# Two fused residual linear layers with per-sample low-rank adapters

A Trainium2 kernel in raw Bass, and a series of changes to it. Each change is traced through the code, then its result is given.

The kernel first combines the two layers' weight matrices, with `eye` added to diagonal blocks, by a block scheme of sums and products over quarters of 512 by 512. Each operand is split into a float32r high part (a scalar-engine or vector-engine copy) and a low remainder (a vector-engine subtraction), and each product step runs three matmuls into a PSUM bank. Blocks of `w1` are turned on the tensor engine by transposes against `eye`, while SBUF buffers are placed by hand through `at`. A loop over eight samples, with the first and last peeled, multiplies each input by the combined blocks and adds the low-rank terms. Every engine has its own instruction stream, and counted semaphores alone order reads behind writes across engines.

## The inputs

The reference program's inputs, by name, type and shape:

~~~text
x: float32 [8, 256, 1024]
itok_B_0_2: int32 [8]
itok_B_0_23: int32 [8]
L0_cond_W: float32 [1024, 1024]
L0_cond_lora_A: float32 [5, 1024, 32]
L0_cond_lora_B_w: float32 [1024, 32]
L1_cond_W: float32 [1024, 1024]
L1_cond_b: float32 [1024]
L1_cond_lora_As: float32 [32, 1024, 16]
L1_cond_lora_Bs: float32 [32, 16, 1024]
~~~

## The kernel

This version passes the check below. Parts that the changes do not touch are left out, as marked.

~~~python
from contextlib import ExitStack
import concourse.bass as bass
from concourse import mybir
F32 = mybir.dt.float32
F32R = mybir.dt.float32r
I32 = mybir.dt.int32
ALU = mybir.AluOpType
COPY = mybir.ActivationFunctionType.Copy
P = 128
LORA0_SCALE = 16 / 32
LORA1_SCALE = 32 / 16
def two_layer_lora_kernel(nc, x, label0, slot1, w0, a0, b0w, w1, bias, a1, b1, out):
    B, S, D = x.shape
    NL, _, R0 = a0.shape
    NS, _, R1 = a1.shape
    KT = D // P
    CH = S
    G1 = B * R1
    H = D // 2
    HK = KT // 2
    GR = P // 32
    assert (S, D, R0, R1, B) == (256, 1024, 32, 16, 8)
    base = (nc.sbuf_base + 31) // 32 * 32
    SLOT = HK * H * 4
    EYE = 23 * SLOT
    INDEX = EYE + P * 4
    B0A1 = INDEX + 256
    U = B0A1 + 1024
    P_HI = U + 3 * S * 4
    P_LO = P_HI + D * 4
    B1_RAW = P_LO + D * 4
    B0_ST = B1_RAW + D * 4
    B0_RAW = B0_ST + 12 * P * 4
    CT = B0_RAW + 12 * R0 * 4
    C = CT + 3 * H * 4
    def at(name, shape, dt, offset):
        size = 4
        for n in shape[1:]:
            size *= n
        assert base + offset + size <= nc.sbuf_usable_end, name
        return nc.alloc_sbuf_tensor_at(name, shape, dt, offset=base + offset)
    def big(name, slot, dt=F32R):
        return at(name, [P, HK, H], dt, slot * SLOT)
    a11, a11_hi, a11_lo = big("a11", 0, F32), big("a11_hi", 1), big("a11_lo", 2)
    b11, b11_hi, b11_lo = big("b11", 3, F32), big("b11_hi", 4), big("b11_lo", 5)
    a12, a12_hi, a12_lo = big("a12", 6, F32), big("a12_hi", 16), big("a12_lo", 17)
# ... lines 47 to 65 left out
    v22_lo, v22_hi = big("v22_lo", 3), big("v22_hi", 1)
    vt1, vt1_lo, vt1_hi = big("vt1", 14, F32), big("vt1_lo", 14), big("vt1_hi", 2)
    vt2, vt2_lo, vt2_hi = big("vt2", 22, F32), big("vt2_lo", 11), big("vt2_hi", 17)
    vt3, vt3_lo, vt3_hi = big("vt3", 19, F32), big("vt3_lo", 19), big("vt3_hi", 16)
    vt4, vt4_lo, vt4_hi = big("vt4", 22, F32), big("vt4_lo", 22), big("vt4_hi", 7)
    raw = at("raw", [P, KT * CH], F32, 5 * SLOT)
    xt = at("xt", [P, 4, HK, P], F32, 10 * SLOT)
    lhs = at("lhs", [P, 16, KT, CH], F32R, 6 * SLOT)
    lhs_lo, lhs_hi = lhs[:, 0, :, :], lhs[:, 15, :, :]
    s_sum = at("s_sum", [P, 4, HK, P], F32, 8 * SLOT)
    s_hi = at("s_hi", [P, 4, HK, P], F32R, 0 * SLOT)
    s_lo = at("s_lo", [P, 4, HK, P], F32R, 18 * SLOT)
    y = at("y", [P, 4, H], F32, 15 * SLOT)
    eye = at("eye", [P, P], F32, EYE)
    index = at("index", [1, 2 * B], I32, INDEX)
    index_f = at("index_f", [1, 2 * B], F32, INDEX + 64)
    index_wrap = at("index_wrap", [1, 2 * B], F32, INDEX + 128)
    index_ok = at("index_ok", [1, 2 * B], I32, INDEX + 192)
    b0a1 = at("b0a1", [P, 64], F32R, B0A1)
    b0a1_parts = at("b0a1_parts", [P, G1], F32R, 4 * SLOT)
    b0a1_all = at("b0a1_all", [R0, G1], F32, B0A1 + 64 * 4)
    b0_st = at("b0_st", [P, 12, P], F32R, B0_ST)
    b0_raw = at("b0_raw", [P, 12, R0], F32, B0_RAW)
    a1_raw = at("a1_raw", [P, KT, B, R1], F32, CT)
    a1_st = at("a1_st", [P, KT, 2, G1], F32R, C)
    a1_hi, a1_lo = a1_st[:, :, 0, :], a1_st[:, :, 1, :]
    a1d_hi = at("a1d_hi", [P, HK, G1], F32R, B1_RAW)
    a1d = at("a1d", [P, HK, G1], F32, B1_RAW + HK * G1 * 4)
    a1d_lo = at("a1d_lo", [P, HK, G1], F32R, B1_RAW + HK * G1 * 4)
    ct = at("ct", [G1, D], F32, CT)
    q_part = at("q_part", [R0, H], F32, CT + D * 4)
    q = at("q", [R0, H], F32, U + S * 4)
    c_hi = at("c_hi", [P, KT, G1], F32R, C)
    c_lo = at("c_lo", [P, KT, G1], F32R, C + KT * G1 * 4)
    ac = at("ac", [P, KT, P], F32R, B0_ST)
    a0_raw = at("a0_raw", [P, KT, R0], F32, B0_RAW)
    u_st = at("u_st", [P, S], F32R, U)
    u_sum = at("u_sum", [64, S], F32, U + S * 4)
    hh = at("hh", [64, S], F32R, B1_RAW)
    e_st = at("e_st", [P, S], F32R, 4 * SLOT + G1 * 4)
    e_raw = at("e_raw", [P, H], F32, P_LO)
    e_p = at("e_p", [P, H], F32R, P_LO + H * 4)
    e_hi = at("e_hi", [P, H], F32R, B0_ST + KT * P * 4)
    bias_mask = at("bias_mask", [P, 1], F32, B0A1 + 768)
    low_mask = at("low_mask", [P, 1], F32, B0A1 + 800)
    u_part = at("u_part", [64, S], F32, U + 2 * S * 4)
    p_hi = at("p_hi", [P, D], F32R, P_HI)
    b1_raw = at("b1_raw", [P, D], F32, B1_RAW)
    m1_sum = at("m1_sum", [P, H], F32, CT)
    u2_sum = at("u2_sum", [P, H], F32, CT + H * 4)
    z_sum = at("z_sum", [P, H], F32, CT + 2 * H * 4)
    with ExitStack() as ctx:
        bank = [ctx.enter_context(nc.psum_tensor(f"bank{n}", [P, 512], F32)) for n in range(8)]
        def sem(name):
            return ctx.enter_context(nc.semaphore(name))
        index_in = sem("index_in")
        n11_in = [sem(f"n11_in{j}") for j in range(HK)]
        n21_in = [sem(f"n21_in{j}") for j in range(HK)]
        n22_in = [sem(f"n22_in{j}") for j in range(2)]
        n12_in = [sem(f"n12_in{j}") for j in range(2)]
        a11_in = [sem(f"a11_in{j}") for j in range(HK)]
        a12_in = [sem(f"a12_in{j}") for j in range(HK)]
        a22_in = [sem(f"a22_in{j}") for j in range(2)]
# ... lines 129 to 145 left out
        w1_made, w1_hi_made, w1_lo_made = sem("w1_made"), sem("w1_hi_made"), sem("w1_lo_made")
        w0_hi_made, w0_lo_made = sem("w0_hi_made"), sem("w0_lo_made")
        t_hi_made, t_lo_made = sem("t_hi_made"), sem("t_lo_made")
        T3_AT, T2_AT, T1_AT, T4_AT = 0, 2, 4, 6
# ... lines 150 to 172 left out
        u_most_made, u_sum_made = sem("u_most_made"), sem("u_sum_made")
        corr_done, h_made, u_hi_made, u_lo_made = sem("corr_done"), sem("h_made"), sem("u_hi_made"), sem("u_lo_made")
        e_st_made, m2_done = sem("e_st_made"), sem("m2_done")
        u0_hi_made, u0_lo_made = sem("u0_hi_made"), sem("u0_lo_made")
# ... lines 177 to 182 left out
        BANK_A, BANK_B, BANK_C, BANK_D, BANK_E, U_BANK = bank[:6]
        LOW = bank[0:4]
        HIGH = [bank[5], bank[4], bank[7], bank[6]]
        TURN_BANK = [bank[n] for n in (6, 7, 4, 5, 6, 7, 4, 5, 6, 7, 4, 6, 7, 4, 6, 7)]
        TURNED_THERE = {4: 0, 5: 1, 6: 2, 7: 3, 8: 4, 9: 5, 10: 6, 11: 8, 12: 9, 13: 10, 14: 11, 15: 12}
        Q_BANK = [bank[5], bank[6]]
        C_BANK = [bank[4], bank[5]]
        B0A1_BANK = bank[7]
        HALF_BANK = [bank[6], bank[7]]
        CT_BANK = [bank[4], bank[7]]
        C11, C12, C21, C22 = range(4)
        halves = [slice(0, H), slice(H, D)]
        ROW_TILE = {C11: 0, C12: 0, C21: 1, C22: 1}
        HALF = {C11: 0, C12: 1, C21: 0, C22: 1}
        PAIR = [slice(0, 2), slice(2, 4)]
        sides = [slice(0, H // 2), slice(H // 2, H)]
        def quarter(t, g):
            return t[:, HK * (g % 2):HK * (g % 2) + HK, P * (g // 2):P * (g // 2) + P]
        def last_half(h):
            dst = out[B - 1, :, sides[h]].rearrange("(p odd) i -> odd p i", odd=2)
            return dst[0], y[:, C11, sides[h]]
        def both_parts(k):
            return lhs[:, 0:16:15, k, :]
# ... lines 206 to 209 left out
            def load_a(tile, a, b, j, there):
                sp.dma_start(tile[:, j, :], w0_v[:, b, j, a, :]).then_inc(there, 16)
            def load_n(tile, n, b, j, there):
                sp.dma_start(tile[:, j, :, :], w1_v[:, n, :, b, j, :]).then_inc(there, 16)
# ... lines 214 to 239 left out
            def load_x(b):
                for g in range(GR):
                    src = x[bass.DynSlice(b, 1), :, :].rearrange("o (sl sb) (t i) -> sl (o sb t) i", sl=32, i=P)
                    sp.dma_start(raw[32 * g:32 * g + 32, :].rearrange("p (st r) -> p st r", r=32),
                                 src[:, :, 32 * g:32 * g + 32]).then_inc(x_in, 16)
            def load_a0(b):
                lab = sp.value_load(index_ok[0:1, bass.DynSlice(b, 1)], min_val=0, max_val=NL - 1)
                src = a0[bass.DynSlice(lab, 1), :, :].rearrange("o (t p) k -> p (o t) k", p=P)
                sp.dma_start(a0_raw[:, :, :], src).then_inc(a0_in, 16)
# ... lines 249 to 278 left out
            def next_x(b):
                sp.wait_ge(xt_made, 4 * b + 8)
                load_x(b + 2)
# ... lines 282 to 301 left out
        def _(pool):
            def tt(out_ap, one, other, op, made):
                nc.gpsimd.tensor_tensor(out_ap, one, other, op).then_inc(made, 1)
            nc.gpsimd.memset(eye[:, :], 0.0).then_inc(eye_steps, 1)
            pool.wait_ge(eye_steps, 1)
            nc.gpsimd.affine_select(out=eye[:, :], in_=eye[:, :], compare_op=ALU.not_equal, fill=1.0, base=0,
                                    pattern=[[-1, P]], channel_multiplier=1).then_inc(eye_steps, 1)
            pool.wait_ge(eye_steps, 2)
            def add_eye_n(tile, j, made):
                tt(tile[:, j, j, :], tile[:, j, j, :], eye[:, :], ALU.add, made)
            def add_eye_a(tile, j, made):
                part = tile[:, j, P * j:P * j + P]
                tt(part, part, eye[:, :], ALU.add, made)
# ... lines 315 to 325 left out
            pool.wait_ge(zeroed, 1)
            nc.gpsimd.memset(u_st[32:64, :].bitcast(F32), 0.0).then_inc(zeroed, 1)
            pool.wait_ge(zeroed, 2)
            nc.gpsimd.memset(e_raw[:, :], 0.0).then_inc(zeroed, 1)
# ... lines 330 to 332 left out
            for j in range(HK):
                pool.wait_ge(a22_in[j // 2], 32)
                add_eye_a(a22, j, w0_eyed)
            nc.gpsimd.memset(bias_mask[:, :], -1.0).then_inc(eye_steps, 1)
            nc.gpsimd.memset(low_mask[:, :], 0.0).then_inc(eye_steps, 1)
            pool.wait_ge(eye_steps, 4)
            nc.gpsimd.affine_select(out=low_mask[:, :], in_=low_mask[:, :], compare_op=ALU.is_ge, fill=-1.0,
# ... lines 340 to 350 left out
            def adapter_columns(b):
                cols = bass.DynSlice(b * R1, R1)
                for at_col in (R0, R0 + R1):
                    nc.gpsimd.tensor_copy(ac[:, :, at_col:at_col + R1],
                                          c_hi[:, :, cols].bitcast(F32)).then_inc(ac_c_made, 1)
                    nc.gpsimd.tensor_copy(ac[:, :, 64 + at_col:64 + at_col + R1],
                                          c_lo[:, :, cols].bitcast(F32)).then_inc(ac_c_made, 1)
            def b0a1_columns(b):
                part = b0a1_parts[:, bass.DynSlice(b * R1, R1)]
                for at_col in (R0, R0 + R1):
                    nc.gpsimd.tensor_copy(b0a1[:, at_col:at_col + R1], part.bitcast(F32)).then_inc(ac_c_made, 1)
            pool.wait_ge(c_lo_made, 2)
            adapter_columns(0)
            pool.wait_ge(v_done, M4 + HK)
            nc.gpsimd.memset(b0a1_parts[:, :].bitcast(F32), 0.0).then_inc(zeroed, 1)
            nc.gpsimd.memset(b0a1[:, :].bitcast(F32), 0.0).then_inc(zeroed, 1)
            nc.gpsimd.memset(e_st[:, :].bitcast(F32), 1.0).then_inc(zeroed, 1)
            pool.wait_ge(zeroed, 7)
# ... lines 369 to 371 left out
            def batch(b):
                pool.wait_ge(u_done, b + 1)
                adapter_columns(b + 1)
                pool.wait_ge(corr_done, b + 1)
                b0a1_columns(b + 1)
            batch(0)
# ... lines 378 to 380 left out
        def _(act):
            def copy(out_ap, in_ap, made, scale=1.0):
                nc.scalar.activation(out_ap, in_ap, COPY, scale=scale).then_inc(made, 1)
            def high(tile, of, part, made):
                copy(tile[:, part, :], of[:, part, :], made)
            def bank_copy(tile, m, ps, made):
                copy(tile[:, m, :], ps[:, :], made)
            def a11_high(j):
                act.wait_ge(a11_in[j], 16)
                act.wait_ge(w0_eyed, j + 1)
                high(a11_hi, a11, j, w0_hi_made)
            def b11_high(j):
                act.wait_ge(turned, j + 1)
                bank_copy(b11_hi, j, TURN_BANK[j], w1_hi_made)
            def b11_copy(j):
                act.wait_ge(w1_lo_made, j + 1)
                bank_copy(b11, j, TURN_BANK[j], w1_made)
            for j in range(2):
                b11_high(j)
                b11_copy(j)
            act.wait_ge(w0_hi_made, 3)
            for j in range(2, HK):
                a11_high(j)
# ... lines 404 to 406 left out
            def b22_copies(h):
                for j in range(2 * h, 2 * h + 2):
                    act.wait_ge(turned, T22_AT[j] + 1)
                    bank_copy(b22, j, TURN_BANK[T22_AT[j]], w1_made)
            def s3_high(h):
                act.wait_ge(s3_made, h + 1)
                high(s3_hi, s3, PAIR[h], vs_hi_made)
            def t3_high(h):
                act.wait_ge(t3_made, 2 * h + 2)
                high(t3_hi, t3, PAIR[h], t_hi_made)
# ... lines 417 to 450 left out
            def q_half(h):
                act.wait_ge(q_done, h + 1)
                copy(q_part[:, :], Q_BANK[h][64:96, :], q_part_made, LORA0_SCALE)
            def p_high(h):
                act.wait_ge(q_made, h + 1)
                copy(p_hi[0:R0, halves[h]], q[:, :], p_q_made)
                copy(p_hi[64:64 + R0, halves[h]], q[:, :], p_q_made)
# ... lines 458 to 482 left out
            def v11_high(m):
                act.wait_ge(v11_made, m + 1)
                copy(v11_hi[:, m, :], v11[:, m, :], v11_hi_made)
# ... lines 486 to 494 left out
            def a0_high(b):
                act.wait_ge(a0_in, 16 * b + 16)
                copy(ac[:, :, 0:R0], a0_raw[:, :, :], ac_a0h_made)
            def b1_high(b):
                act.wait_ge(b1_in, 96 * b + 96)
                copy(p_hi[32:64, :], b1_raw[96:128, :], b1_hi_made)
                copy(e_hi[:, :], e_raw[:, :], b1_hi_made)
            def a_high(b, g):
                act.wait_ge(xt_made, 4 * b + g + 1)
                copy(quarter(lhs_hi, g), xt[:, g, :, :], a_hi_made[g])
            def s_high(b, j):
                act.wait_ge(s_sum_made, 4 * b + j + 1)
                copy(s_hi[:, j, :, :], s_sum[:, j, :, :], s_hi_made[j])
# ... lines 508 to 539 left out
            act.wait_ge(zeroed, 5)
            copy(b0a1_parts[0:R0, :], b0a1_all[:, :], b0a1_hi_made)
            copy(b0a1_parts[64:64 + R0, :], b0a1_all[:, :], b0a1_hi_made)
            def batch(b, first, final):
                if not first:
# ... lines 545 to 556 left out
                act.wait_ge(u_sum_made, b + 1)
                copy(u_st[0:R0, :], u_sum[0:R0, :], u0_hi_made)
                copy(u_st[96:96 + R0, :], u_sum[0:R0, :], u0_hi_made)
                if not final:
                    a_high(b + 1, 0)
# ... lines 562 to 577 left out
                if not final:
# ... lines 579 to 595 left out
                    s_high(b + 1, 3)
            batch(0, True, False)
            with act.Fori(1, B - 1) as b:
                batch(b, False, False)
            batch(B - 1, False, True)
        @block.vector
        def _(dve):
            def tt(out_ap, one, other, op, made):
                nc.vector.tensor_tensor(out_ap, one, other, op).then_inc(made, 1)
            def low(tile, of, hi, part, made):
                tt(tile[:, part, :], of[:, part, :], hi[:, part, :].bitcast(F32), ALU.subtract, made)
            def adapter_numbers():
                dve.wait_ge(index_in, 32)
                nc.vector.tensor_copy(index_f[:, :], index[:, :]).then_inc(index_steps, 1)
                dve.wait_ge(index_steps, 1)
                for n, (lo, hi) in ((NL, (0, B)), (NS, (B, 2 * B))):
                    last = nc.vector.tensor_scalar(index_wrap[:, lo:hi], index_f[:, lo:hi], 0.0, float(n),
                                                   ALU.is_lt, ALU.mult)
                last.then_inc(index_steps, 1)
                dve.wait_ge(index_steps, 2)
                tt(index_f[:, :], index_f[:, :], index_wrap[:, :], ALU.add, index_steps)
                dve.wait_ge(index_steps, 3)
                for n, (lo, hi) in ((NL, (0, B)), (NS, (B, 2 * B))):
                    last = nc.vector.tensor_scalar(index_ok[:, lo:hi], index_f[:, lo:hi], 0.0, float(n - 1),
                                                   ALU.max, ALU.min)
                last.then_inc(index_steps, 1)
            def b11_low(j):
                dve.wait_ge(w1_hi_made, j + 1)
                tt(b11_lo[:, j, :], TURN_BANK[j][:, :], b11_hi[:, j, :].bitcast(F32), ALU.subtract, w1_lo_made)
            def a11_low(j):
                dve.wait_ge(w0_hi_made, j + 2)
                low(a11_lo, a11, a11_hi, j, w0_lo_made)
            dve.wait_ge(eye_steps, 2)
            dve.wait_ge(n11_in[0], 16)
            tt(n11[:, 0, 0, :], n11[:, 0, 0, :], eye[:, :], ALU.add, n_eyed)
            for j in range(2):
                dve.wait_ge(a11_in[j], 16)
                part = a11[:, j, P * j:P * j + P]
                tt(part, part, eye[:, :], ALU.add, w0_eyed)
                dve.wait_ge(w0_eyed, j + 1)
                for cols in sides if j == 0 else (slice(0, H),):
                    nc.vector.tensor_copy(a11_hi[:, j, cols], a11[:, j, cols]).then_inc(w0_hi_made, 1)
                b11_low(j)
                a11_low(j)
            adapter_numbers()
            for j in range(2, HK):
                a11_low(j)
                b11_low(j)
            def b0_sum():
                dve.wait_ge(b0_in, 16)
                tt(b0_raw[:, KT:12, :], b0_raw[:, 0:HK, :], b0_raw[:, HK:KT, :], ALU.add, b0s_made)
            def b0_low():
                dve.wait_ge(b0s_made, 1)
                dve.wait_ge(b0_hi_made, 1)
                tt(b0_st[:, :, 64:64 + R0], b0_raw[:, :, :], b0_st[:, :, 0:R0].bitcast(F32), ALU.subtract, b0_lo_made)
            def t1_sum(j):
                dve.wait_ge(w1_made, j + 1)
                tt(t1[:, j, :], TURN_BANK[T12_AT[j]][:, :], b11[:, j, :], ALU.subtract, t1_made)
            def t3_sum(j):
                dve.wait_ge(turned, T12_AT[j] + 1)
                dve.wait_ge(w1_made, HK + j + 1)
                tt(t3[:, j, :], TURN_BANK[T12_AT[j]][:, :], b22[:, j, :], ALU.subtract, t3_made)
            def t3_low(h):
                dve.wait_ge(t_hi_made, T3_AT + h + 1)
                low(t3_lo, t3, t3_hi, PAIR[h], t_lo_made)
            def s3_low(h):
                dve.wait_ge(vs_hi_made, S3_AT + h + 1)
                low(s3_lo, s3, s3_hi, PAIR[h], vs_lo_made)
            def v11_low(m):
                dve.wait_ge(v11_hi_made, m + 1)
                low(v11_lo, v11, v11_hi, m, v11_lo_made)
            def q_half(h):
                dve.wait_ge(q_part_made, h + 1)
                if h:
                    dve.wait_ge(p_q_made, 2)
                nc.vector.scalar_tensor_tensor(out=q[:, :], in0=Q_BANK[h][0:R0, :], scalar=LORA0_SCALE,
                                               in1=q_part[:, :], op0=ALU.mult, op1=ALU.add).then_inc(q_made, 1)
            def p_low(h):
                dve.wait_ge(p_q_made, 2 * h + 2)
                tt(p_hi[96:128, halves[h]], q[:, :], p_hi[0:R0, halves[h]].bitcast(F32), ALU.subtract, p_ql_made)
            def s3_sum(h):
                dve.wait_ge(turned, 2 * h + 2)
                dve.wait_ge(w0_eyed, HK)
                dve.wait_ge(a21_in[h], 32)
                tt(s3[:, PAIR[h], :], a21[:, PAIR[h], :], a11[:, PAIR[h], :], ALU.subtract, s3_made)
            def s1_sum(h):
                dve.wait_ge(w0_eyed, HK + 2 * h + 2)
                dve.wait_ge(s3_made, h + 1)
                tt(s1[:, PAIR[h], :], a21[:, PAIR[h], :], a22[:, PAIR[h], :], ALU.add, s1_made)
            def t2_sum(h):
                dve.wait_ge(t1_made, 2 * h + 2)
                tt(t2[:, PAIR[h], :], b22[:, PAIR[h], :], t1[:, PAIR[h], :], ALU.subtract, t2_made)
            def s2_sum(h):
                dve.wait_ge(s1_made, h + 1)
                tt(s2[:, PAIR[h], :], s1[:, PAIR[h], :], a11[:, PAIR[h], :], ALU.subtract, s2_made)
            def t2_low(h):
                dve.wait_ge(t_hi_made, T2_AT + h + 1)
                low(t2_lo, t2, t2_hi, PAIR[h], t_lo_made)
            def s2_low(h):
                dve.wait_ge(vs_hi_made, S2_AT + h + 1)
                low(s2_lo, s2, s2_hi, PAIR[h], vs_lo_made)
            def s1_low(h):
                dve.wait_ge(vs_hi_made, S1_AT + h + 1)
                dve.wait_ge(s2_made, h + 1)
                low(s1_lo, s1, s1_hi, PAIR[h], vs_lo_made)
            def a22_low(h):
                dve.wait_ge(w0_hi_made, 2 * HK + h + 2)
                dve.wait_ge(s1_made, h + 1)
                low(a22_lo, a22, a22_hi, PAIR[h], w0_lo_made)
            def b22_low(h):
                dve.wait_ge(w1_hi_made, 2 * HK + h + 1)
                dve.wait_ge(t2_made, h + 1)
                low(b22_lo, b22, b22_hi, PAIR[h], w1_lo_made)
            def s4_sum(h):
                dve.wait_ge(s2_made, h + 1)
                dve.wait_ge(w0_lo_made, HK + 2 * h + 2)
                tt(s4[:, PAIR[h], :], s2[:, PAIR[h], :], a12[:, PAIR[h], :], ALU.subtract, s4_made)
            def t4_sum(h):
                dve.wait_ge(t2_made, h + 1)
                dve.wait_ge(w1_made, 2 * HK + 2 * h + 2)
                tt(t4[:, PAIR[h], :], b21[:, PAIR[h], :], t2[:, PAIR[h], :], ALU.subtract, t4_made)
# ... lines 717 to 745 left out
            def b21_low(j):
                dve.wait_ge(w1_made, 2 * HK + j + 1)
                tt(b21_lo[:, j, :], TURN_BANK[T21_AT[j]][:, :], b21_hi[:, j, :].bitcast(F32), ALU.subtract, w1_lo_made)
# ... lines 749 to 753 left out
            for j in range(HK):
                dve.wait_ge(w0_hi_made, HK + j + 2)
                low(a12_lo, a12, a12_hi, j, w0_lo_made)
            t4_sum(1)
# ... lines 758 to 769 left out
            nc.vector.scalar_tensor_tensor(out=b0a1_all[:, :], in0=B0A1_BANK[0:R0, 0:G1], scalar=LORA0_SCALE,
                                           in1=q_part[:, 0:G1], op0=ALU.mult, op1=ALU.add).then_inc(b0a1_all_made, 1)
            dve.wait_ge(b0a1_all_made, 1)
            nc.vector.scalar_tensor_tensor(out=b0a1_all[:, :], in0=B0A1_BANK[0:R0, G1:2 * G1], scalar=LORA0_SCALE,
                                           in1=b0a1_all[:, :], op0=ALU.mult, op1=ALU.add).then_inc(b0a1_all_made, 1)
            s1_low(0)
            s1_low(1)
# ... lines 777 to 781 left out
            def t1_low(h):
                dve.wait_ge(t_hi_made, T1_AT + h + 1)
                low(t1_lo, t1, t1_hi, PAIR[h], t_lo_made)
            def t4_low(h):
                dve.wait_ge(t_hi_made, T4_AT + h + 1)
                low(t4_lo, t4, t4_hi, PAIR[h], t_lo_made)
            def v11_sum(m):
                dve.wait_ge(v_done, M2 + m + 1)
                dve.wait_ge(vm1_made, m + 1)
                tt(v11[:, m, :], HIGH[m][:, :], m1[:, m, :], ALU.add, v11_made)
# ... lines 792 to 830 left out
                def total(j, one, other, op):
                    tt(s_sum[:, j, :, :], one, other, op, s_sum_made)
# ... lines 833 to 847 left out
            def a0_low(b):
                dve.wait_ge(ac_a0h_made, b + 1)
                tt(ac[:, :, 64:64 + R0], a0_raw[:, :, :], ac[:, :, 0:R0].bitcast(F32), ALU.subtract, ac_a0l_made)
            def b1_low(b):
                dve.wait_ge(b1_hi_made, 2 * b + 2)
                nc.vector.scalar_tensor_tensor(out=e_p[:, :], in0=e_hi[:, :].bitcast(F32), scalar=bias_mask[:, 0:1],
                                               in1=e_raw[:, :], op0=ALU.mult, op1=ALU.add).then_inc(b1_lo_made, 1)
            def a_low(b, g):
                dve.wait_ge(a_hi_made[g], b + 1)
                tt(quarter(lhs_lo, g), xt[:, g, :, :], quarter(lhs_hi, g).bitcast(F32), ALU.subtract, a_lo_made[g])
            def s_low(b, j):
                dve.wait_ge(s_hi_made[j], b + 1)
                tt(s_lo[:, j, :, :], s_sum[:, j, :, :], s_hi[:, j, :, :].bitcast(F32), ALU.subtract, s_lo_made[j])
            def turn_next(b, quarters):
                for g in quarters:
                    dve.wait_ge(a_lo_made[g], b)
                    turn_x(b, (g,))
# ... lines 865 to 869 left out
            def h_sum(b):
                dve.wait_ge(corr_done, b + 1)
                tt(u_sum[32:64, :], BANK_E[32:64, 0:S], u_sum[32:64, :], ALU.add, h_made)
            def u0_low(b):
                dve.wait_ge(u0_hi_made, 2 * b + 1)
                tt(u_st[64:64 + R0, :], u_sum[0:R0, :], u_st[0:R0, :].bitcast(F32), ALU.subtract, u0_lo_made)
# ... lines 876 to 891 left out
            def v22_vt1(m):
                dve.wait_ge(v22_hi_made, m + 1)
                tt(v22_lo[:, m, :], LOW[m][:, :], v22_hi[:, m, :].bitcast(F32), ALU.subtract, v22_lo_made)
                tt(vt1[:, m, :], LOW[m][:, :], vt2[:, m, :], ALU.subtract, vt1_made)
# ... lines 896 to 915 left out
            def vt4_low(m):
                dve.wait_ge(vt4_hi_made, m + 1)
                dve.wait_ge(vt4_made, m + 1)
                low(vt4_lo, vt4, vt4_hi, m, vt4_lo_made)
            def batch(b, first, final):
# ... lines 921 to 928 left out
                if first:
# ... lines 930 to 933 left out
                    turn_next(b + 1, range(1, 3))
                else:
                    dve.wait_ge(u_lo_made, b)
                    u_total(b)
# ... lines 938 to 946 left out
                def z_second():
                    dve.wait_ge(m7_done, b + 1)
                    dve.wait_ge(z_made, b + 1)
                    tt(z_sum[:, :], BANK_D[:, :], z_sum[:, :], ALU.add, z2_made)
# ... lines 951 to 955 left out
                if first:
                    vt4_low(0)
                else:
                    z_second()
                u_low(b)
# ... lines 961 to 990 left out
                if first:
                    a_low(b + 1, 3)
                quarter_out(C22, BANK_E, z_sum)
                quarter_out(C12, BANK_C, u2_sum)
                if not final:
                    s_low(b + 1, 3)
                quarter_out(C21, BANK_D, u2_sum)
                if not (first or final):
                    a_low(b + 1, 3)
                if final:
                    dve.wait_ge(y_out[C11], 16 * b)
                    for h in range(2):
                        dve.wait_ge(half_done, h + 1)
                        tt(y[:, C11, sides[h]], HALF_BANK[h][:, 0:H // 2], m1_sum[:, sides[h]], ALU.add, half_made)
            batch(0, True, False)
            with dve.Fori(1, B - 1) as b:
                batch(b, False, False)
            batch(B - 1, False, True)
        @block.tensor
        def _(pe):
            def mm(ps, lhsT, rhs, start, stop, more=False):
                return nc.tensor.matmul(ps, lhsT, rhs, start=start, stop=stop, skip_group_check=more)
            def warm_up(turns):
                for n in range(turns):
                    nc.tensor.transpose(Q_BANK[0][:, P * (n % 4):P * (n % 4) + P], eye[:, :], eye[:, :])
            def row_tile(tile, j, m):
                return tile[:, j, P * m:P * m + P]
            taken = ([(w1_made, j + 1) for j in range(HK)] + [(w1_made, HK + 1), (w1_made, HK + 2)]
                     + [(t1_made, 1), (t1_made, 2)] + [(w1_made, HK + 3), (w1_made, HK + 4)]
                     + [(t1_made, 3), (t1_made, 4)] + [(w1_lo_made, HK + 1)])
            def turn(tile, j, n, eyed=0):
                ps = TURN_BANK[n]
                if n in TURNED_THERE:
                    pe.wait_ge(*taken[TURNED_THERE[n]])
                for t in sorted(range(HK), key=lambda o: eyed > 0 and o == j):
                    if eyed and t == j:
                        pe.wait_ge(n_eyed, eyed)
                    last = nc.tensor.transpose(ps[:, P * t:P * t + P], tile[:, j, t, :], eye[:, :])
                last.then_inc(turned, 1)
            def turn_b11(j):
                pe.wait_ge(n11_in[j], 16)
                turn(n11, j, j, j + 1)
            def turn_b22(j):
                pe.wait_ge(n22_in[j // 2], 32)
                turn(n22, j, T22_AT[j], HK + j + 1)
            def turn_b12(j):
                pe.wait_ge(n12_in[j // 2], 32)
                turn(n12, j, T12_AT[j])
            def turn_b21(j):
                pe.wait_ge(n21_in[j], 16)
                turn(n21, j, T21_AT[j])
            def step(ps, a, b, j, m, start, stop, more=False):
                hi, lo = row_tile(a[0], j, m), row_tile(a[1], j, m)
                mm(ps[:, :], hi, b[0][:, j, :], start, False, more)
                mm(ps[:, :], hi, b[1][:, j, :], False, False, more)
                return mm(ps[:, :], lo, b[0][:, j, :], False, stop, more)
            def row_product(ps, a, b, m, start, done):
                for j in range(HK):
                    last = step(ps, a, b, j, m, start and j == 0, j == HK - 1, not start)
                last.then_inc(done, 1)
            A11, A12, A22 = (a11_hi, a11_lo), (a12_hi, a12_lo), (a22_hi, a22_lo)
            B11, B21, B22 = (b11_hi, b11_lo), (b21_hi, b21_lo), (b22_hi, b22_lo)
            S1, S2, S3, S4 = (s1_hi, s1_lo), (s2_hi, s2_lo), (s3_hi, s3_lo), (s4_hi, s4_lo)
            T1, T2, T3, T4 = (t1_hi, t1_lo), (t2_hi, t2_lo), (t3_hi, t3_lo), (t4_hi, t4_lo)
            def vm1_high(j):
                pe.wait_ge(w1_hi_made, j + 1)
                if j > 0:
                    pe.wait_ge(w0_hi_made, j + 2)
                for m in range(HK):
                    if j == 0 and m in (0, 2):
                        pe.wait_ge(w0_hi_made, 1 + m // 2)
                    mm(LOW[m][:, :], row_tile(a11_hi, j, m), b11_hi[:, j, :], j == 0, False)
                pe.wait_ge(w1_lo_made, j + 1)
                for m in range(HK):
                    mm(LOW[m][:, :], row_tile(a11_hi, j, m), b11_lo[:, j, :], False, False)
            def vm1_low(j):
                pe.wait_ge(w0_lo_made, j + 1)
                for m in range(HK):
                    last = mm(LOW[m][:, :], row_tile(a11_lo, j, m), b11_hi[:, j, :], False, j == HK - 1)
                    if j == HK - 1:
                        last.then_inc(v_done, 1)
            def by_halves(h, a, b, m, done):
                for j in (2 * h, 2 * h + 1):
                    last = step(LOW[m], a, b, j, m, False, j == HK - 1, True)
                if h == 1:
                    last.then_inc(done, 1)
            def q_step(ps, k, b, j, start, stop):
                mm(ps[:, :], b0_st[:, k, :], b[0][:, j, :], start, False)
                return mm(ps[:, :], b0_st[:, k, :], b[1][:, j, :], False, stop)
            def c_step(ps, a, b, j, start, stop):
                mm(ps[:, :], a[0], b[0][:, j, :], start, False)
                mm(ps[:, :], a[0], b[1][:, j, :], False, False)
                return mm(ps[:, :], a[1], b[0][:, j, :], False, stop)
            def c_first(half, b):
                for j in range(HK):
                    k = HK * half + j
                    last = c_step(C_BANK[0], (a1_hi[:, k, :], a1_lo[:, k, :]), b, j, k == 0, k == KT - 1)
                return last
            zeros = nc.const_aps.tensor_like(0.0, eye[:, :])
            for n in range(6):
                mm(Q_BANK[0][:, 64 * n:64 * n + 64], zeros, zeros[:, 0:64], True, True)
            pe.wait_ge(eye_steps, 2)
            warm_up(7)
            turn_b11(0)
            warm_up(6)
            vm1_high(0)
            turn_b11(1)
            vm1_low(0)
            vm1_high(1)
            turn_b11(2)
            turn_b11(3)
            vm1_low(1)
            vm1_high(2)
            turn_b22(0)
            turn_b22(1)
            turn_b12(0)
            turn_b12(1)
            vm1_low(2)
            vm1_high(3)
            turn_b22(2)
            turn_b22(3)
            vm1_low(3)
            pe.wait_ge(b0_lo_made, 1)
            pe.wait_ge(t1_made, 2)
            for j in range(HK):
                q_step(Q_BANK[0], j, B11, j, j == 0, False)
            turn_b12(2)
            turn_b12(3)
# ... lines 1119 to 1137 left out
            for j in range(HK):
                pe.wait_ge(w1_lo_made, HK + j + 1)
                last = q_step(Q_BANK[0], HK + j, B21, j, False, j == HK - 1)
            last.then_inc(q_done, 1)
            pe.wait_ge(a1_lo_made, 1)
# ... lines 1143 to 1146 left out
            for k in range(KT):
                last = mm(B0A1_BANK[:, 0:2 * G1], b0_st[:, k, :],
                          a1_st[:, k, :, :].rearrange("p part g -> p (part g)"), k == 0, k == KT - 1)
            last.then_inc(b0a1_done, 1)
            for j in range(HK):
                q_step(Q_BANK[1], j, T3, j, j == 0, False)
            pe.wait_ge(w1_lo_made, 2 * HK + 2)
            for j in range(HK):
                last = q_step(Q_BANK[1], KT + j, B22, j, False, j == HK - 1)
            last.then_inc(q_done, 1)
            for m in range(HK):
# ... lines 1158 to 1163 left out
                if m == 3:
                    pe.wait_ge(q_made, 2)
                row_product(HIGH[m], A12, B21, m, True, v_done)
            pe.wait_ge(vs_lo_made, S4_AT + 2)
            for m in range(HK):
# ... lines 1169 to 1180 left out
            for m in range(HK):
                pe.wait_ge(vy_made, m + 1)
                row_product(LOW[m], S1, T1, m, False, v_done)
                if m == 0:
                    pe.wait_ge(ct_made, 2)
                    for h in range(2):
                        pe.wait_ge(vt2_made, h + 2)
                        for e in range(HK):
                            last = nc.tensor.transpose(CT_BANK[h][:, P * e:P * e + P],
                                                       ct[:, H * h + P * e:H * h + P * e + P], eye[:, :])
                        last.then_inc(ct_turned, 1)
            pe.wait_ge(t_lo_made, T4_AT + 2)
            for m in range(HK):
                if m == 0:
                    pe.wait_ge(ct_made, 2)
                if m in (1, 2):
                    pe.wait_ge(c_lo_made, m)
                if m == 3:
                    pe.wait_ge(vt2_made, HK)
                row_product(HIGH[m], A22, T4, m, True, v_done)
            def u_product():
                for k in range(KT):
                    done = mm(U_BANK[:, :], ac[:, k, :], both_parts(k), k == 0, k == KT - 1)
                done.then_inc(u_done, 1)
            def corr():
                mm(BANK_E[0:64, 0:S], b0a1[:, :], u_st[:, :], True, True).then_inc(corr_done, 1)
            def low_rank(ps, n, start=False, cols=slice(0, H)):
                t, first_col = ROW_TILE[n], H * HALF[n]
                return mm(ps, u_st[:, P * t:P * t + P], p_hi[:, first_col + cols.start:first_col + cols.stop],
                          start, True, not start)
            def low_rank_rest(ps, n, cols=slice(0, H)):
                t, rows = ROW_TILE[n], slice(32 * n, 32 * n + 32)
                return nc.tensor.matmul(ps, e_st[rows, P * t:P * t + P], e_p[rows, cols], start=False, stop=True,
                                        skip_group_check=True, tile_position=(32 * n, 0))
            def product(ps, left, right, start, done=None, corrects=False):
                for k in range(HK):
                    (a_h, a_l), (b_h, b_l) = left(k), right(k)
                    mm(ps[:, :], a_h, b_h, start and k == 0, False, not start)
                    if corrects and k == 0:
                        corr()
                    mm(ps[:, :], a_h, b_l, False, False, not start)
                    last = mm(ps[:, :], a_l, b_h, False, k == HK - 1, not start)
                if done is not None:
                    last.then_inc(done, 1)
            def a_of(g):
                def left(k):
                    kt, rows = HK * (g % 2) + k, slice(P * (g // 2), P * (g // 2) + P)
                    return lhs_hi[:, kt, rows], lhs_lo[:, kt, rows]
                return left
            def s_of(j):
                return lambda k: (s_hi[:, j - 1, k, :], s_lo[:, j - 1, k, :])
            def of(hi, lo):
                return lambda k: (hi[:, k, :], lo[:, k, :])
            def batch(b, first, final):
                pe.wait_ge(a_lo_made[0], b + 1)
                if first:
                    pe.wait_ge(v11_lo_made, HK)
                    pe.wait_ge(vt1_made, 1)
                else:
                    pe.wait_ge(c_made[C11], b)
                product(BANK_A, a_of(0), of(v11_hi, v11_lo), True, m1_done)
                pe.wait_ge(s_lo_made[1], b + 1)
                if first:
                    pe.wait_ge(vt2_lo_made, HK)
                    pe.wait_ge(vt1_made, 2)
                else:
                    pe.wait_ge(u2_made, b)
                product(BANK_B, s_of(2), of(vt2_hi, vt2_lo), True, m6_done)
                for g in range(1, 4):
                    pe.wait_ge(a_lo_made[g], b + 1)
                pe.wait_ge(ac_a0l_made, b + 1)
                pe.wait_ge(ac_c_made, 6 * b + 4)
                if first:
                    pe.wait_ge(v21_made, 2)
                else:
                    pe.wait_ge(u_sum_made, b)
                u_product()
                pe.wait_ge(s_lo_made[0], b + 1)
                if first:
                    pe.wait_ge(vt1_lo_made, HK)
                    pe.wait_ge(vt1_made, HK)
                else:
                    pe.wait_ge(c_made[C12], b)
                product(BANK_C, s_of(1), of(vt1_hi, vt1_lo), True, m5_done)
                pe.wait_ge(s_lo_made[2], b + 1)
                if first:
                    pe.wait_ge(vt3_lo_made, HK)
                else:
                    pe.wait_ge(c_made[C21], b)
                product(BANK_D, s_of(3), of(vt3_hi, vt3_lo), True, m7_done)
                if not first:
                    pe.wait_ge(c_made[C22], b)
# ... lines 1273 to 1284 left out
                if not final:
                    product(BANK_A, *second, False, m2_done, corrects=True)
                    h_ready()
                    low_rank(BANK_A[:, :], C11)
                    low_rank(BANK_E[:, :], C22, start=True)
                pe.wait_ge(s_lo_made[3], b + 1)
                pe.wait_ge(z_made, b + 1)
# ... lines 1292 to 1294 left out
                if final:
                    h_ready()
                    low_rank(BANK_E[:, :], C22, start=True)
                    for h in range(2):
                        low_rank(HALF_BANK[h][:, 0:H // 2], C11, start=True, cols=sides[h])
# ... lines 1300 to 1305 left out
                low_rank_rest(BANK_D[:, :], C21)
                low_rank_rest(BANK_E[:, :], C22).then_inc(c_done[C22], 1)
                if final:
                    for h in range(2):
# ... lines 1310 to 1328 left out
_INS = ["x", "itok_B_0_2", "itok_B_0_23", "L0_cond_W", "L0_cond_lora_A", "L0_cond_lora_B_w",
        "L1_cond_W", "L1_cond_b", "L1_cond_lora_As", "L1_cond_lora_Bs"]
def kernel(**inputs):
# ... lines 1332 to 1338 left out
    for name in _INS:
        a = _np.ascontiguousarray(inputs[name])
        arrays[f"in_{name}"] = a
        args.append(nc.dram_tensor(f"in_{name}", a.shape, _mybir.dt.from_np(a.dtype), kind="ExternalInput").ap())
    out = nc.dram_tensor("out", inputs["x"].shape, _mybir.dt.float32, kind="ExternalOutput").ap()
# ... lines 1344 to 1347 left out
~~~

## The check

Each version is built for the chip and then run in the instruction-level simulator with its race detector on. The run must end, and the outputs must be finite and agree with the reference within bounds. A version can fail by a data race (a PSUM bank conflict among them), a semaphore race, a deadlock, NaN or inf, wrong values, a read of memory that it has not written, or a refusal by the build. The simulator fills memory that was never written with NaN and refuses most reads of bytes that still belong to an earlier tile.

## Change 1, to the kernel above

~~~diff
--- before.py
+++ after.py
@@ -628,13 +628,16 @@
             dve.wait_ge(eye_steps, 2)
             dve.wait_ge(n11_in[0], 16)
             tt(n11[:, 0, 0, :], n11[:, 0, 0, :], eye[:, :], ALU.add, n_eyed)
+            def a11_high(j, cols):
+                nc.vector.tensor_copy(a11_hi[:, j, cols], a11[:, j, cols]).then_inc(w0_hi_made, 1)
             for j in range(2):
                 dve.wait_ge(a11_in[j], 16)
+                if j == 0:
+                    a11_high(0, sides[1])
                 part = a11[:, j, P * j:P * j + P]
                 tt(part, part, eye[:, :], ALU.add, w0_eyed)
                 dve.wait_ge(w0_eyed, j + 1)
-                for cols in sides if j == 0 else (slice(0, H),):
-                    nc.vector.tensor_copy(a11_hi[:, j, cols], a11[:, j, cols]).then_inc(w0_hi_made, 1)
+                a11_high(j, slice(0, H) if j else sides[0])
                 b11_low(j)
                 a11_low(j)
             adapter_numbers()
@@ -1056,9 +1059,9 @@
                 pe.wait_ge(w1_hi_made, j + 1)
                 if j > 0:
                     pe.wait_ge(w0_hi_made, j + 2)
-                for m in range(HK):
+                for m in (2, 3, 0, 1) if j == 0 else range(HK):
                     if j == 0 and m in (0, 2):
-                        pe.wait_ge(w0_hi_made, 1 + m // 2)
+                        pe.wait_ge(w0_hi_made, 2 - m // 2)
                     mm(LOW[m][:, :], row_tile(a11_hi, j, m), b11_hi[:, j, :], j == 0, False)
                 pe.wait_ge(w1_lo_made, j + 1)
                 for m in range(HK):
@@ -1092,7 +1095,7 @@
             pe.wait_ge(eye_steps, 2)
             warm_up(7)
             turn_b11(0)
-            warm_up(6)
+            warm_up(5)
             vm1_high(0)
             turn_b11(1)
             vm1_low(0)
~~~

The vector engine now casts columns sides[1] of a11 row 0 into a11_hi before adding eye, casting sides[0] afterwards, while vm1_high(0) takes m in the order 2, 3, 0, 1 and one warm-up transpose is dropped. Two things are to be checked: whether each w0_hi_made value awaited in vm1_high(0) covers the columns then read, and whether the eye addition touches no column of a11 cast before it.

The vector queue raises `w0_hi_made` to 1 after `a11_high(0, sides[1])`, columns 256 to 511 of row 0, to 2 after `sides[0]`, columns 0 to 255, and to 3 after row 1 in full. In `vm1_high(0)` the value `2 - m // 2` is 1 before m = 2 and 2 before m = 0. `row_tile(a11_hi, 0, m)` takes 128 columns from 128m, so m = 2 and 3 read 256 to 511 behind value 1, and m = 0 and 1 read 0 to 255 behind value 2. `a11_low(j)` waits for j + 2: both halves of row 0, then row 1.

For j = 0 the eye addition writes `a11[:, 0, 0:128]`. The early cast reads columns 256 to 511, loaded before `a11_in[0]` reaches 16, so they share no column. The `sides[0]` cast, which holds columns 0 to 127, waits for `w0_eyed` at 1.

Each `LOW[m]` is its own bank and gets its start matmul before the second loop accumulates. The remaining warm-up transposes write only `bank[5]` and increment nothing.

Verdict: it passes the check.

Result: the version passed the check.

## Change 2, to the kernel above

~~~diff
--- before.py
+++ after.py
@@ -1056,9 +1056,9 @@
                 pe.wait_ge(w1_hi_made, j + 1)
                 if j > 0:
                     pe.wait_ge(w0_hi_made, j + 2)
-                for m in range(HK):
+                for m in (2, 3, 0, 1) if j == 0 else range(HK):
                     if j == 0 and m in (0, 2):
-                        pe.wait_ge(w0_hi_made, 1 + m // 2)
+                        pe.wait_ge(w0_hi_made, 2 - m // 2)
                     mm(LOW[m][:, :], row_tile(a11_hi, j, m), b11_hi[:, j, :], j == 0, False)
                 pe.wait_ge(w1_lo_made, j + 1)
                 for m in range(HK):
~~~

For j = 0 the tensor engine's vm1_high now takes m in the order 2, 3, 0, 1, waiting for w0_hi_made at 1 before m = 2 and at 2 before m = 0. Two things are to be checked: whether the first increment of w0_hi_made follows the cast of a11_hi columns sides[1], and whether each LOW[m] still receives its start matmul before its accumulating ones.

The vector loop is unchanged: for j = 0 it runs `for cols in sides`, casting `sides[0]`, columns 0 to 255, and then `sides[1]`, columns 256 to 511, each with one increment of `w0_hi_made`. Value 1 therefore stands for columns 0 to 255 only. The tensor engine now starts with m = 2, where `2 - m // 2` is 1, and `row_tile(a11_hi, 0, 2)` reads columns 256 to 383. Their cast is the one that raises the semaphore to 2.

The other wait in `vm1_high(0)` ahead of that matmul, `pe.wait_ge(w1_hi_made, j + 1)`, follows the scalar engine's copy into `b11_hi` and says nothing of the second cast. At m = 2 the matmul into `LOW[2]` reads `a11_hi` with no order against its writer, a data race that on a chip can feed uncast bytes. The wait for 2 comes only before m = 0, after m = 2 and m = 3 have been issued.

The accumulation order is sound: the four `LOW[m]` are `bank[0]` to `bank[3]`, and each has its start matmul in the first loop, before the `b11_lo` loop adds to it.

Verdict: it fails with a data race.

Result: the version failed with a data race.

~~~text
RaceCondition: Single-core race (core 0)
READ(a11_hi_50) without proper synchronization with prior op WRITE(a11_hi_50) which is DVE instruction #4, but this READ is only synchronized with DVE instructions through #3.
Prior Instruction I-1072 : DVE TensorCopy out=[dt.float32r@a11_hi_50_set+256:[[2048, 128], [1, 256]]] in=[dt.float32@a11_49_set+256:[[2048, 128], [1, 256]]]  update:S[w0_hi_made]++1
Current Instruction I-1676 :  PE Matmult wait:S[w0_hi_made]>=1 out=[dt.float32@bank2_set:[[512, 128], [1, 512]]] in=[dt.float32r@b11_hi_53_set:[[2048, 128], [1, 512]], dt.float32r@a11_hi_50_set+256:[[2048, 128], [1, 128]]] start_tensor_calc=True stop_tensor_calc=False tile_size=(128, 128) tile_position=(0, 0) 
~~~

## Change 3, on top of change 1

This one passes the check and is taken as given; later changes start from it.

~~~diff
--- before.py
+++ after.py
@@ -3,6 +3,7 @@
 from concourse import mybir
 F32 = mybir.dt.float32
 F32R = mybir.dt.float32r
+BF16 = mybir.dt.bfloat16
 I32 = mybir.dt.int32
 ALU = mybir.AluOpType
 COPY = mybir.ActivationFunctionType.Copy
@@ -25,7 +26,7 @@
     EYE = 23 * SLOT
     INDEX = EYE + P * 4
     B0A1 = INDEX + 256
-    U = B0A1 + 1024
+    U = B0A1 + 1280
     P_HI = U + 3 * S * 4
     P_LO = P_HI + D * 4
     B1_RAW = P_LO + D * 4
@@ -81,9 +82,9 @@
     index_f = at("index_f", [1, 2 * B], F32, INDEX + 64)
     index_wrap = at("index_wrap", [1, 2 * B], F32, INDEX + 128)
     index_ok = at("index_ok", [1, 2 * B], I32, INDEX + 192)
-    b0a1 = at("b0a1", [P, 64], F32R, B0A1)
+    b0a1 = at("b0a1", [P, P], F32R, B0A1)
     b0a1_parts = at("b0a1_parts", [P, G1], F32R, 4 * SLOT)
-    b0a1_all = at("b0a1_all", [R0, G1], F32, B0A1 + 64 * 4)
+    b0a1_all = at("b0a1_all", [R0, G1], F32, B0A1 + P * 4)
     b0_st = at("b0_st", [P, 12, P], F32R, B0_ST)
     b0_raw = at("b0_raw", [P, 12, R0], F32, B0_RAW)
     a1_raw = at("a1_raw", [P, KT, B, R1], F32, CT)
@@ -106,8 +107,8 @@
     e_raw = at("e_raw", [P, H], F32, P_LO)
     e_p = at("e_p", [P, H], F32R, P_LO + H * 4)
     e_hi = at("e_hi", [P, H], F32R, B0_ST + KT * P * 4)
-    bias_mask = at("bias_mask", [P, 1], F32, B0A1 + 768)
-    low_mask = at("low_mask", [P, 1], F32, B0A1 + 800)
+    bias_mask = at("bias_mask", [P, 1], F32, B0A1 + 1024)
+    low_mask = at("low_mask", [P, 1], F32, B0A1 + 1056)
     u_part = at("u_part", [64, S], F32, U + 2 * S * 4)
     p_hi = at("p_hi", [P, D], F32R, P_HI)
     b1_raw = at("b1_raw", [P, D], F32, B1_RAW)
@@ -1014,8 +1015,9 @@
             def mm(ps, lhsT, rhs, start, stop, more=False):
                 return nc.tensor.matmul(ps, lhsT, rhs, start=start, stop=stop, skip_group_check=more)
             def warm_up(turns):
+                ones = nc.const_aps.tensor(1.0, [P, H // 2], BF16)
                 for n in range(turns):
-                    nc.tensor.transpose(Q_BANK[0][:, P * (n % 4):P * (n % 4) + P], eye[:, :], eye[:, :])
+                    mm(Q_BANK[0][:, sides[n % 2]], ones[:, 0:P], ones, True, True)
             def row_tile(tile, j, m):
                 return tile[:, j, P * m:P * m + P]
             taken = ([(w1_made, j + 1) for j in range(HK)] + [(w1_made, HK + 1), (w1_made, HK + 2)]
@@ -1089,11 +1091,8 @@
                     k = HK * half + j
                     last = c_step(C_BANK[0], (a1_hi[:, k, :], a1_lo[:, k, :]), b, j, k == 0, k == KT - 1)
                 return last
-            zeros = nc.const_aps.tensor_like(0.0, eye[:, :])
-            for n in range(6):
-                mm(Q_BANK[0][:, 64 * n:64 * n + 64], zeros, zeros[:, 0:64], True, True)
+            warm_up(14)
             pe.wait_ge(eye_steps, 2)
-            warm_up(7)
             turn_b11(0)
             warm_up(5)
             vm1_high(0)
@@ -1206,7 +1205,7 @@
                     done = mm(U_BANK[:, :], ac[:, k, :], both_parts(k), k == 0, k == KT - 1)
                 done.then_inc(u_done, 1)
             def corr():
-                mm(BANK_E[0:64, 0:S], b0a1[:, :], u_st[:, :], True, True).then_inc(corr_done, 1)
+                mm(BANK_E[:, 0:S], b0a1[:, :], u_st[:, :], True, True).then_inc(corr_done, 1)
             def low_rank(ps, n, start=False, cols=slice(0, H)):
                 t, first_col = ROW_TILE[n], H * HALF[n]
                 return mm(ps, u_st[:, P * t:P * t + P], p_hi[:, first_col + cols.start:first_col + cols.stop],
~~~

## Change 4, on top of change 3

~~~diff
--- before.py
+++ after.py
@@ -26,7 +26,7 @@
     EYE = 23 * SLOT
     INDEX = EYE + P * 4
     B0A1 = INDEX + 256
-    U = B0A1 + 1280
+    U = B0A1 + 1024
     P_HI = U + 3 * S * 4
     P_LO = P_HI + D * 4
     B1_RAW = P_LO + D * 4
~~~

The offset U, from which u_st and all later buffers are placed, goes from B0A1 + 1280 to B0A1 + 1024, while b0a1, b0a1_all, bias_mask and low_mask stay where they are. Two things are to be checked: whether bias_mask and low_mask share no live bytes with u_st, and whether b1_low reads in every batch the bias_mask values that the gpsimd code wrote.

`bias_mask` stays at `B0A1 + 1024` and `low_mask` at `B0A1 + 1056`. `u_st` now starts at `B0A1 + 1024` and takes 256 × 4 = 1,024 bytes per partition. Its column 0 is therefore `bias_mask` and its column 8 is `low_mask`, on all 128 partitions.

The gpsimd queue zeroes `u_st[32:64, :]` first and later runs `memset(bias_mask[:, :], -1.0)`. Rows 0 to 31 and 64 to 127 of `u_st` are written afterwards by the `u0_hi_made` copies printed in the scalar batch and by `u0_low`, but in rows 32 to 63 the mask is the later writer. `corr()` in batch 0 reads `u_st[:, :]`, all rows, and meets bytes that still belong to `bias_mask`, so the read is refused.

The second place is broken too. Once `copy(u_st[0:R0, :], u_sum[0:R0, :], u0_hi_made)` has run, `bias_mask` holds adapter values there, and `b1_low(1)` would scale by them, which harms a chip. That comes later: `b1_low(1)` overwrites `e_p`, which batch 0's `low_rank_rest` reads behind `corr()` on the tensor queue.

Verdict: it reads memory that it has not written, or goes out of bounds.

Result: the version read memory that it had not written, or went out of bounds.

~~~text
RuntimeError: Attempt to read data for sbuf tensor u_st_148 (id: 105) accessed memory that's potentially conflicting with
  - bias_mask_155 (line 42, 
~~~
